# A change to a kernel

A Trainium2 kernel in Tile for eight cores. Each change is traced through the code before it is run; then its result is given, and at the end why.

## The inputs

From the reference program:

~~~python
kernel_name = 'mk_macaron_d1_jaxref_r4_2dcbd9'
~~~

The reference program's inputs, by name, type and shape, before any split over the cores:

~~~text
L0_attn_x: bfloat16 [8, 512, 512]
L0_attn_Wq: bfloat16 [512, 1024]
L0_attn_Wk: bfloat16 [512, 256]
L0_attn_Wv: bfloat16 [512, 128]
L0_attn_Wo: bfloat16 [512, 512]
L0_attn_lq1: bfloat16 [16, 32]
L0_attn_lq2: bfloat16 [16, 32]
L0_attn_lk1: bfloat16 [16, 32]
L0_attn_lk2: bfloat16 [16, 32]
L0_attn_rms_w: bfloat16 [32]
L0_ffn_router_w: bfloat16 [512, 16]
L0_ffn_router_b: bfloat16 [16]
L0_ffn_expert_w: bfloat16 [512, 512]
L0_ffn_expert_b: bfloat16 [512]
~~~

## The kernel

This version passes the check below. Parts that the changes do not touch are left out, as marked.

~~~python
import contextlib
import numpy as np
import ml_dtypes
import concourse.tile as tile
import concourse.bass as bass
from concourse import mybir
from concourse.libnrt import PhysicalAddress, get_dma_mask_from_physical, logical_to_physical_core_id
F32 = mybir.dt.float32
F16 = mybir.dt.float16
BF16 = mybir.dt.bfloat16
I32 = mybir.dt.int32
ALU = mybir.AluOpType
ACTF = mybir.ActivationFunctionType
AX = mybir.AxisListType
# ... lines 15 to 21 left out
def _consts():
    p = np.arange(128)
    ident = np.eye(128, dtype=np.float32)
    sel32 = (p[:, None] % 32 == p[None, :] % 32).astype(np.float32)
    m32 = np.where(np.arange(32)[None, :] > (p[:, None] % 32), NEG, 0.0).astype(np.float32)
    ones = np.ones((128, 128), np.float32)
# ... lines 28 to 33 left out
    rope = np.zeros((128, 4, 2, 64), np.float32)
    for t in range(4):
        for q in range(128):
            ang = np.float32(128 * t + q) * np.broadcast_to(theta, (2, 2, 16))
            rope[q, t, 0] = np.cos(ang).reshape(-1)
            rope[q, t, 1] = (np.sin(ang) * sign).reshape(-1)
    rope = rope.reshape(128, 512).astype(np.float16)
# ... lines 41 to 43 left out
    k16 = np.arange(16)
    selr = np.zeros((128, 256), np.float32)
    for r2 in range(2):
        for k in range(16):
            R, e = k // 2, k % 2
            selr[k, r2 * 128:(r2 + 1) * 128] = ((e_ == e) & (part * 2 + r2 == R))
    blk = (e_[:, None] == e_[None, :]).astype(np.float32)
    oht = (thr[:, None] == k16[None, :]).astype(np.float32)
    ohe = (e_[:, None] == np.arange(2)[None, :]).astype(np.float32)
    pick = np.zeros((128, 128), np.float32)
    pick[0, :] = 1
    pick[64, :] = 1
    lamsel = np.zeros((128, 128), np.float32)
    lamoh = np.zeros((128, 4), np.float32)
    for h in range(16):
# ... lines 59 to 65 stand in the diff
    for r in range(7):
        ci[:, r] = thr.astype(np.int64) << (26 - 4 * r)
    return cb, rope, cf, cs, ci, c16
def kernel(tc, ins, outs):
# ... lines 70 to 80 left out
    with contextlib.ExitStack() as es:
        P1 = es.enter_context(tc.sbuf_pool(name="persist", bufs=1))
        W = es.enter_context(tc.sbuf_pool(name="work", bufs=2))
        W4 = es.enter_context(tc.sbuf_pool(name="work4", bufs=4))
        PE_ = es.enter_context(tc.psum_pool(name="pse", bufs=4))
        PD = es.enter_context(tc.psum_pool(name="psd", bufs=2))
        PM = es.enter_context(tc.psum_pool(name="psm", bufs=1))
# ... lines 88 to 98 left out
        nc.scalar.activation(warm[:, 1:2], warm[:, 0:1], ACTF.Exp)
        nc.sync.dma_start(out=cb[:, 128:256], in_=cb_d[:, 128:256])
        cf = P1.tile([128, cf_np.shape[1]], F32, name="cf")
        nc.sync.dma_start(out=cf[:], in_=cf_d[:])
# ... lines 103 to 106 left out
        nc.sync.dma_start(out=Wkv[:, :, 384:400], in_=ins["L0_ffn_router_w"].rearrange("(c p) n -> p c n", p=128))
        nc.sync.dma_start(out=Wkv[:, :, 0:256], in_=ins["L0_attn_Wk"].rearrange("(c p) n -> p c n", p=128))
        nc.sync.dma_start(out=Wkv[:, :, 256:384], in_=ins["L0_attn_Wv"].rearrange("(c p) n -> p c n", p=128))
        rope = P1.tile([128, 4, 2, 64], F16, name="rope")
        nc.sync.dma_start(out=rope[:], in_=rope_d[:].rearrange("p (t s n) -> p t s n", t=4, s=2))
        We_t = P1.tile([128, 4096], BF16, name="We", tag="We")
        We = We_t[:, 0:2048].rearrange("p (c n) -> p c n", c=4)
        nc.sync.dma_start(out=We, in_=ins["L0_ffn_expert_w"].rearrange("(c p) n -> p c n", p=128))
        be = P1.tile([1, 512], BF16, name="be")
        nc.sync.dma_start(out=be[:], in_=ins["L0_ffn_expert_b"].rearrange("(o n) -> o n", o=1))
        cs = P1.tile([16, 388], F32, name="cs")
# ... lines 118 to 120 left out
        c16 = P1.tile([128, 144], F16, name="c16")
# ... lines 122 to 124 left out
        for i, nm in enumerate(["lq1", "lk1", "lq2", "lk2"]):
# ... lines 126 to 132 left out
        ident = cb[:, 0:128]
        ones = cb[:, 128:256]
# ... lines 135 to 146 stand in the diff
        ident16 = c16[:, 16:144]
        state = {}
        def weight_prep():
            csr_ps = PM.tile([128, 16], F32, name="csr_ps", tag="mm")
            for c in range(4):
                nc.tensor.matmul(csr_ps[:], ones, rw[:, c, :], start=(c == 0), stop=(c == 3))
            rb_ps = PM.tile([128, 16], F32, name="rb_ps", tag="mm")
            nc.tensor.matmul(rb_ps[:], ones[0:1, :], rb[:], start=True, stop=True)
# ... lines 155 to 159 left out
        def attn_prep():
            vt = P1.tile([128, 4, 4, 33], BF16, name="vt")
            nc.gpsimd.memset(vt[:], 1.0)
            kz = P1.tile([128, 4, 2, 512], F16, name="kz")
            nc.gpsimd.memset(kz[:], 0.0)
            state.update(kz=kz, vt=vt)
# ... lines 166 to 190 left out
        def stats(tag):
# ... lines 192 to 195 left out
            rstd = P1.tile([128, 4], F32, name="rstd" + tag)
# ... lines 197 to 210 left out
        class FFN:
# ... lines 212 to 217 left out
            def pre_steps(self, t, l0):
# ... lines 219 to 234 left out
                yield
                nc.vector.tensor_copy(self.ST[:, t * 128:(t + 1) * 128], stp)
            def normed(self, t):
                nc.gpsimd.tensor_scalar(out=self.xn[:, t, :], in0=self.x[:, t, :], scalar1=self.mv[:, t, 0:1], scalar2=self.rstd[:, t:t + 1], op0=ALU.subtract, op1=ALU.mult)
            def turned(self, t):
                tr(self.xn[:, t, :], self.xT, t)
            def expert(self, t):
                u = PE_.tile([128, 512], F32, name="u", tag="en")
                for c in range(4):
                    nc.tensor.matmul(u[:], self.xT[:, c, t * 128:(t + 1) * 128], We[:, c, :], start=(c == 0), stop=False)
                nc.tensor.matmul(u[:], ones[0:1, :], be[:], start=False, stop=True)
                nc.scalar.mul(self.y[:, t, :], u[:], 0.5)
            def exchange(self):
                self.recv = P1.tile([16, 512], F32, name="recv" + self.tag, tag="recv")
                with tc.collective(replica_groups=RG, shared_outs=[self.recv[:]], sems=1) as cc:
                    (sem,) = cc.sems
                    inc = cc.remote_dma_broadcast_einops(self.recv[:], self.ST[:], remote_sem=sem, rearrange="R (S e) t -> S (R e) t")
                    cc.wait_inc(sem, inc, acquire=[self.recv[:]])
            def select(self, fill=lambda where: None):
                tag, recv = self.tag, self.recv
                vps = [PE_.tile([128, 512], F32, name="vps%d" % i, tag="en")[:] for i in range(2)]
                for r2 in range(2):
                    nc.tensor.matmul(vps[r2], selr[0:16, r2 * 128:(r2 + 1) * 128], recv[:], start=True, stop=True)
                vals_t = P1.tile([128, 1024], F32, name="vals" + tag, tag="vals")
# ... lines 259 to 264 stand in the diff
                bs_i = P1.tile([128, NR], I32, name="bs_i" + tag)
                nc.vector.memset(lo_i[:, 0:1], 0)
                for r in range(NR):
                    s = 26 - 4 * r
                    th = ci[:, 0:1] if r == 0 else thr_i[:, r:r + 1]
                    junk = P1.tile([128, 1024], BF16, name="junk")
                    cnt = W.tile([128, 1], F16, name="cnt")
                    nc.vector.tensor_scalar(out=junk[:], in0=vals, scalar1=th.bitcast(F32), scalar2=0.0,
                                            op0=ALU.is_ge, op1=ALU.add, accum_out=cnt[:])
                    tot = PM.tile([128, 16], F32, name="tot", tag="mm")
                    for e in range(2):
                        pe = slice(64 * e, 64 * e + 64)
                        nc.tensor.matmul(tot[pe, :], cnt[pe, 0:1].broadcast_to([64, 64]), c16[pe, 0:16], start=True, stop=True)
                    if r + 1 < NR:
                        nc.vector.tensor_tensor(out=bs_i[:, r:r + 1], in0=lo_i[:, r:r + 1], in1=ci[:, r + 1:r + 2], op=ALU.bitwise_or)
                    fill(r)
# ... lines 281 to 283 left out
                    nc.vector.tensor_scalar(out=j2[:, 1:16], in0=tot[:, 1:16], scalar1=255.5, scalar2=float(2 ** 23 if big else 2 ** (23 - s)),
                                            op0=ALU.is_ge, op1=ALU.add, accum_out=idx[:])
# ... lines 286 to 291 left out
                nc.vector.tensor_scalar(out=tsel[:], in0=ohe, scalar1=lo_i[:, NR:NR + 1].bitcast(F32), scalar2=None, op0=ALU.mult)
                tps = PM.tile([128, 2], F32, name="tps", tag="mm")
                nc.tensor.matmul(tps[:], pick, tsel[:], start=True, stop=True)
# ... lines 295 to 297 left out
                with tc.collective(replica_groups=RG, shared_outs=[tall[:]], sems=1) as cc:
                    (sem,) = cc.sems
                    inc = cc.remote_dma_broadcast_einops(tall[:], tmine[:], remote_sem=sem, repeat="R p f -> S p R f")
                    cc.wait_inc(sem, inc, acquire=[tall[:]])
                fill("wait")
# ... lines 303 to 312 left out
        st, mv, rstd = f1.st, f1.mv, f1.rstd
        xrT = P1.tile([128, 4, 512], BF16, name="xrT", tag="xrT")
        lg = PM.tile([128, 4, 16], F32, name="lg1", tag="at")
        vxe = P1.tile([128, 4], F32, name="vxe")
        stdx = P1.tile([128, 4], F32, name="stdx")
# ... lines 318 to 332 left out
        def keep_warm(n):
            wps = PD.tile([128, 512], F32, name="wps", tag="dT")
            for i in range(n):
                nc.tensor.matmul(wps[:], ident, x_sb[:, i % 4, :], start=True, stop=True)
        keep_warm(7)
        def b16(ap):
            return ap.unsqueeze(2).broadcast_to([128, 4, 16])
        xn = P1.tile([128, 4, 512], BF16, name="xn1", tag="x1a")
        def norm(eng, t):
            eng.tensor_scalar(out=xn[:, t, :], in0=x_sb[:, t, :], scalar1=mv[:, t, 0:1], scalar2=rstd[:, t:t + 1], op0=ALU.subtract, op1=ALU.mult)
        l1 = W.tile([128, 4, 16], F32, name="l1a")
        nc.vector.tensor_tensor(out=l1[:], in0=csr[:].unsqueeze(1).broadcast_to([128, 4, 16]), in1=b16(mv[:, :, 0]), op=ALU.mult)
        nc.vector.tensor_tensor(out=l1[:], in0=lg[:], in1=l1[:], op=ALU.add)
        nc.vector.tensor_tensor(out=l1[:], in0=l1[:], in1=b16(rstd[:]), op=ALU.mult)
        nc.vector.tensor_tensor(out=l1[:], in0=l1[:], in1=rbb[:].unsqueeze(1).broadcast_to([128, 4, 16]), op=ALU.add)
        mx = W.tile([128, 4], F32, name="mx4")
        nc.vector.tensor_reduce(out=mx[:], in_=l1[:], axis=AX.X, op=ALU.max)
        nc.vector.tensor_tensor(out=l1[:], in0=l1[:], in1=b16(mx[:]), op=ALU.subtract)
        nc.scalar.activation(f1.Sx[:], l1[:], ACTF.Exp)
        lgr = P1.tile([128, 4, 16], F32, name="lgr")
        nc.scalar.copy(lgr[:], lg[:])
        norm(nc.vector, 0)
        sm = W.tile([128, 4], F32, name="sm4")
        nc.vector.tensor_reduce(out=sm[:], in_=f1.Sx[:], axis=AX.X, op=ALU.add)
# ... lines 357 to 359 left out
        for t in range(4):
            nc.tensor.transpose(stp[:, t, :], f1.Sx[:, t, :], identf)
        sv = stp[:].rearrange("e t n -> e (t n)")
        nc.vector.tensor_copy(f1.ST[:, 0:256], sv[:, 0:256])
        nc.scalar.copy(f1.ST[:, 256:512], sv[:, 256:512])
        f1.exchange()
        xnT = P1.tile([128, 4, 512], BF16, name="xnT")
        ycT = P1.tile([128, 4, 512], BF16, name="ycT", tag="xrT")
        AB = P1.tile([128, 2, 4, 1408], F16, name="AB", tag="AB")
        y1 = P1.tile([128, 4, 512], F32, name="y1", tag="y")
        cov = P1.tile([128, 4], F32, name="cov")
        yr = P1.tile([128, 4, 16], F32, name="yr")
        sy = P1.tile([128, 2, 4], F32, name="sy")
        my = P1.tile([128, 4], F32, name="my")
        def tr(src, dst, t):
            tp = PD.tile([128, 4, 128], BF16, name="tpf", tag="dT")
            for c in range(4):
                nc.tensor.transpose(tp[:, c, :], src[:, c * 128:(c + 1) * 128], ident)
            nc.scalar.copy(dst[:, :, t * 128:(t + 1) * 128], tp[:])
        for t in range(1, 4):
            norm(nc.vector, t)
# ... lines 381 to 386 stand in the diff
            T = ycT if part else xnT
            if ci == 0:
                Rs[part, t] = W.tile([128, 20, 64], F16, name="R", bufs=3)
            R = Rs[part, t]
            ps = PE_.tile([128, 512], F32, name="pj", tag="en")
            wn = 400 if ci == 2 else 512
            for c in range(4):
                wt = Wkv[:, c, 0:wn] if ci == 2 else Wq[:, c, 512 * ci:512 * ci + 512]
                nc.tensor.matmul(ps[:, 0:wn], T[:, c, t * 128:(t + 1) * 128], wt, start=(c == 0), stop=(c == 3))
            if ci < 2:
                nc.scalar.copy(R[:, 8 * ci:8 * ci + 8, :].rearrange("p h (a w i) -> p (h a) w i", a=2, w=2),
                               ps[:].rearrange("p (m i w) -> p m w i", i=16, w=2))
            else:
                nc.scalar.mul(R[:, 16:20, :].rearrange("p h (a w i) -> p (h a) w i", a=2, w=2),
                              ps[:, 0:256].rearrange("p (m i w) -> p m w i", i=16, w=2), float(1.0 / np.sqrt(D)))
                nc.scalar.copy(AB[:, part, t, 1280:1408], ps[:, 256:384])
                if part:
                    nc.scalar.copy(yr[:, t, :], ps[:, 384:400])
# ... lines 405 to 410 left out
        def rope1(part, t):
            T1 = W.tile([128, 20, 64], F16, name="T1", bufs=3)
            T2 = W.tile([128, 20, 64], F16, name="T2", bufs=3)
            Ts[part, t] = T1, T2
            nc.vector.tensor_tensor(out=T1[:], in0=Rs[part, t][:], in1=rope[:, t, 0, :].unsqueeze(1).broadcast_to([128, 20, 64]), op=ALU.mult)
        def rope2(part, t):
            R = Rs.pop((part, t))
            T1, T2 = Ts.pop((part, t))
            sin = rope[:, t, 1, :].rearrange("p (a w i) -> p a w i", a=2, w=2)
            for w in range(2):
                nc.vector.tensor_tensor(out=half(T2[:], w), in0=half(R[:], 1 - w), in1=sin[:, :, w, :].unsqueeze(1).broadcast_to([128, 20, 2, 16]), op=ALU.mult)
            eng = nc.vector if (part, t) == (1, 3) else nc.gpsimd
            for a in range(2):
                eng.tensor_tensor(out=AB[:, part, t, 0:1024].rearrange("p (a h g e) -> p a g h e", a=2, h=4, g=4)[:, a], in0=q4(T1[:], a), in1=q4(T2[:], a), op=ALU.add)
            eng.tensor_tensor(out=AB[:, part, t, 1024:1280].rearrange("p (a g e) -> p g a e", a=2, g=4), in0=k4(T1[:]), in1=k4(T2[:]), op=ALU.add)
        def expert1(t):
            u = PD.tile([128, 512], F32, name="u1", tag="dT")
            for c in range(4):
                nc.tensor.matmul(u[:], xnT[:, c, t * 128:(t + 1) * 128], We[:, c, :], start=(c == 0), stop=False)
            nc.tensor.matmul(u[:], ones[0:1, :], be[:], start=False, stop=True)
            nc.scalar.activation(y1[:, t, :], u[:], ACTF.Copy, scale=0.5, accum_out=sy[:, 0, t:t + 1])
            sqj = W.tile([128, 512], BF16, name="sqj")
            nc.scalar.activation(sqj[:], u[:], ACTF.Square, scale=0.5, accum_out=sy[:, 1, t:t + 1])
        def centre(t):
            nc.vector.tensor_scalar(out=my[:, t:t + 1], in0=sy[:, 0, t:t + 1], scalar1=1.0 / 512, scalar2=None, op0=ALU.mult)
            ycs[t] = W.tile([128, 512], BF16, name="yc", bufs=4)
            nc.vector.tensor_scalar(out=ycs[t][:], in0=y1[:, t, :], scalar1=my[:, t:t + 1], scalar2=None, op0=ALU.subtract)
        def covar(t):
            cvj = W.tile([128, 512], BF16, name="cvj")
            nc.vector.tensor_tensor_reduce(out=cvj[:], in0=xn[:, t, :], in1=ycs[t][:], scale=1.0, scalar=0.0, op0=ALU.mult, op1=ALU.add, accum_out=cov[:, t:t + 1])
        peq, dvq, done = [], [], set()
        def P(name, need, f, *a):
            peq.append((name, need, f, a))
        def V(name, need, f, *a):
            dvq.append((name, need, f, a))
        def pA(t):
            for i in range(3):
                P("A%d%d" % (t, i), None, proj, 0, t, i)
        def pC(t):
            P("c%d" % t, "yc%d" % t, lambda: tr(ycs[t][:], ycT, t))
        def pB(t):
            for i in range(3):
                P("B%d%d" % (t, i), None, proj, 1, t, i)
        def pU(t):
            P("U%d" % t, None, expert1, t)
        def vR(p, t):
            V("R%d%d" % (p, t), "AB"[p] + "%d2" % t, rope1, p, t)
            V("S%d%d" % (p, t), None, rope2, p, t)
        def vA(t):
            vR(0, t)
        def vB(t):
            vR(1, t)
        def vY(t):
# ... lines 464 to 472 stand in the diff
            if need and need not in done:
                return False
            dvq.pop(0)
            f(*a)
            done.add(name)
            return True
        def run_p():
            name, need, f, a = peq[0]
            while need and need not in done:
                if not run_v():
                    raise RuntimeError(name)
            peq.pop(0)
            f(*a)
            done.add(name)
        def lagged(k):
# ... lines 488 to 490 left out
            if need and (need not in done or need in recent[-k:]):
# ... lines 492 to 494 left out
        def beat(npe, ndv, lag=1):
            for _ in range(npe):
                if peq:
                    recent.append(peq[0][0])
                    run_p()
                    if peq and peq[0][0][0] == "c" and peq[0][1] in done:
                        run_p()
            for _ in range(ndv):
                lagged(lag)
        def fill(where):
            if where == "wait":
                while peq:
# ... lines 507 to 521 stand in the diff
        nc.gpsimd.tensor_scalar(out=sqm[:], in0=sy[:, 1, :], scalar1=1.0 / 512, scalar2=None, op0=ALU.mult)
        nc.gpsimd.tensor_tensor(out=vy[:], in0=sqm[:], in1=vy[:], op=ALU.subtract)
        nc.vector.tensor_tensor(out=cov[:], in0=cov[:], in1=stdx[:], op=ALU.mult)
# ... lines 525 to 527 left out
        nc.vector.tensor_tensor(out=al[:, 0, :], in0=al[:, 0, :], in1=cov[:], op=ALU.add)
        nc.vector.tensor_tensor(out=al[:, 0, :], in0=al[:, 0, :], in1=f1.w[:], op=ALU.mult)
        nc.vector.tensor_tensor(out=al[:, 0, :], in0=al[:, 0, :], in1=vxe[:], op=ALU.add)
        nc.gpsimd.tensor_tensor(out=al[:, 0, :], in0=al[:, 0, :], in1=mhalf[:, 0:4], op=ALU.pow)
        nc.vector.tensor_tensor(out=al[:, 1, :], in0=al[:, 0, :], in1=stdx[:], op=ALU.mult)
        nc.vector.tensor_tensor(out=al[:, 2, :], in0=al[:, 0, :], in1=f1.w[:], op=ALU.mult)
        qT = P1.tile([128, 2, 16, 4, 32], F16, name="qT")
        kz, vt, lam = state["kz"], state["vt"], state["lam"]
        dgx = P1.tile([128, 4, 2, 128], F16, name="dgx")
# ... lines 537 to 563 stand in the diff
        Wor = P1.tile([128, 4, 16], BF16, name="Wor")
        def router_side():
            nb = W.tile([128, 4, 16], F32, name="nb")
            for t in range(4):
                nc.vector.scalar_tensor_tensor(out=nb[:, t, :], in0=csr[:], scalar=my[:, t:t + 1], in1=yr[:, t, :], op0=ALU.mult, op1=ALU.subtract)
            for t in range(4):
                nc.vector.scalar_tensor_tensor(out=nbase[:, t, :], in0=nb[:, t, :], scalar=f1.w[:, t:t + 1], in1=lgr[:, t, :], op0=ALU.mult, op1=ALU.subtract)
            yield
            for h in range(4):
                tp = PM.tile([128, 4, 128], BF16, name="tpw", tag="mm")
                for c in range(4):
                    nc.tensor.transpose(tp[:, c, :], Wo[:, h, 128 * c:128 * c + 128], ident)
                yield
                nc.vector.tensor_copy(WoT[:, h], tp[:])
                yield
            wps = PM.tile([128, 4, 16], F32, name="wor_ps", tag="mm")
            for h in range(4):
                for c in range(4):
                    nc.tensor.matmul(wps[:, h, :], WoT[:, h, c, :], rw[:, c, :], start=(c == 0), stop=(c == 3))
            yield
            nc.vector.tensor_copy(Wor[:], wps[:])
        def residual():
            for t in range(4):
                nc.gpsimd.tensor_scalar(out=x1[:, t, :], in0=y1[:, t, :], scalar1=f1.w[:, t:t + 1], scalar2=None, op0=ALU.mult)
                yield
                nc.gpsimd.tensor_tensor(out=x1[:, t, :], in0=x1[:, t, :], in1=x_sb[:, t, :], op=ALU.add)
                yield
        x2 = P1.tile([128, 4, 512], F32, name="x2", tag="Wq")
        Z2all = P1.tile([128, 16, 4], F32, name="Z2all")
        Zall = P1.tile([128, 16, 4, 2], F32, name="Zall")
        lamc = state["lamc"]
        f2 = FFN("f2")
        J = {}
        atb = PM.tile([128, 512], F32, name="atb", tag="at")
        slots = [0]
        def att_view():
            slots[0] ^= 1
            o = 132 * slots[0]
            return atb[:, o:o + 132].rearrange("p (g d) -> p g d", g=4)
        eeb = P1.tile([128, 16384], BF16, name="eeb", tag="big")
        ees = P1.tile([128, 8192], BF16, name="ees", tag="AB")
        order = [15, 7, 14, 6, 13, 5, 4, 12, 3, 11, 2, 10, 1, 0, 9, 8]
        order_small = [j for j in order if j < 8]
        def ee_view(j):
            if j >= 8:
                o = ((15 - j) % 4) * 4096
                return eeb[:, o:o + 4096].rearrange("p (g a n) -> p g a n", g=4, a=2)
            o = (order_small.index(j) % 4) * 2048
            return ees[:, o:o + 2048].rearrange("p (g a n) -> p g a n", g=4, a=2)
# ... lines 613 to 673 stand in the diff
                    cs = slice(128 * ch, 128 * ch + 128)
                    nc.tensor.matmul(dT[:, i, ch, :], ee[:, g, 0, cs], dg[:, g, :], start=True, stop=False)
# ... lines 676 to 682 stand in the diff
            PT = d["PT%d" % gs[0]]
            if gs[0] == 0:
                d["att"] = att_view()
            for i, g in enumerate(gs):
                for ch in range(nch):
                    nc.tensor.matmul(d["att"][:, g, :], PT[:, i, ch, :], vt[:, ch, g, :], start=(ch == 0), stop=(ch == nch - 1))
        def slow1(j, g):
            n = 32 * (j + 1)
            if g == 0:
                J[j] = dict(nmx=W4.tile([128, 4, 2], F32, name="nmx"), Z=W4.tile([128, 4, 2], F32, name="Z"), ee=[])
            d = J[j]
            if g == 0:
                d["eej"] = ee_view(j)
            ee = d["eej"][:, g]
            tiles = [PE_.tile([128, 512], F32, name="en", tag="en")[:, 0:n] for a in range(2)]
            for a in range(2):
                nc.tensor.matmul(tiles[a], qT[:, a, j, :, :].rearrange("p h q -> p (h q)"), kz[:, g, a, 0:n], start=True, stop=False)
                nc.tensor.matmul(tiles[a][:, n - 32:n], ident, m32, start=False, stop=True)
            for a in range(2):
                nc.vector.tensor_reduce(out=d["nmx"][:, g, a:a + 1], in_=tiles[a], axis=AX.X, op=ALU.max, negate=True)
            for a in range(2):
                nc.scalar.activation(ee[:, a, 0:n], tiles[a], ACTF.Exp, bias=d["nmx"][:, g, a:a + 1], scale=1.0, accum_out=d["Z"][:, g, a:a + 1])
            nc.gpsimd.tensor_tensor(out=ee[:, 0, n - 32:n], in0=ee[:, 0, n - 32:n], in1=m32f, op=ALU.add)
            d["ee"].append(ee)
        def slow_small(j):
            d = J[j]
            Z = d["Z"]
            d["rz"] = rz = W4.tile([128, 4, 2], F32, name="rz")
# ... lines 711 to 717 left out
        def slow2(j, g):
            d = J[j]
            n = 32 * (j + 1)
            nch = (n + 127) // 128
            npad = nch * 128
            gi = g % 2
            if gi == 0:
                d["dT"] = PD.tile([128, 2, 4, 128], BF16, name="dT", tag="dT")
                d["PT"] = W.tile([128, 2, 4, 128], BF16, name="PTs", tag="R", bufs=3)
            dT, PT, ee, M, rz = d["dT"], d["PT"], d["ee"][g], d["M"], d["rz"]
            dd = W.tile([128, 512], BF16, name="dd", tag="T1", bufs=3)
            e1c = W.tile([128, 512], BF16, name="e1c", tag="T1", bufs=3)
            (nc.gpsimd if j < 8 else nc.vector).tensor_scalar(out=e1c[:, 0:n], in0=ee[:, 1, 0:n], scalar1=d["c"][:, g:g + 1], scalar2=None, op0=ALU.mult)
            nc.vector.tensor_tensor(out=dd[:, 0:n], in0=ee[:, 0, 0:n], in1=e1c[:, 0:n], op=ALU.subtract)
            nc.vector.tensor_reduce(out=M[:, g:g + 1], in_=dd[:, 0:n], axis=AX.X, op=ALU.max)
            dn = W.tile([128, 512], BF16, name="dn", tag="T2", bufs=3)
            if npad > n:
                nc.gpsimd.memset(dn[:, n:npad], NEG)
            nc.vector.tensor_scalar(out=dn[:, 0:n], in0=dd[:, 0:n], scalar1=M[:, g:g + 1], scalar2=rz[:, g, 0:1], op0=ALU.subtract, op1=ALU.mult)
            for ch in range(nch):
                nc.tensor.transpose(dT[:, gi, ch, :], dn[:, ch * 128:(ch + 1) * 128], ident)
            if gi == 1:
                nc.scalar.activation(PT[:, :, 0:nch, :], dT[:, :, 0:nch, :], ACTF.Exp)
                for k in range(2):
                    gg = g - 1 + k
# ... lines 743 to 777 stand in the diff
            yield
            aTs = W.tile([128, 4, 4, 32], BF16, name="aTs", tag="yc", bufs=4)
            nc.vector.tensor_scalar(out=aTs[:].rearrange("p h j q -> p j h q"), in0=aT[:], scalar1=state["rmsws"][:], scalar2=None, op0=ALU.mult)
            yield
# ... lines 782 to 787 left out
            yield
            l0 = W.tile([128, 16], F32, name="l0")
            nc.vector.tensor_tensor(out=l0[:], in0=lg2, in1=nbase[:, t, :], op=ALU.subtract)
            nc.vector.tensor_tensor(out=x2[:, t, :], in0=op[:], in1=x1[:, t, :], op=ALU.add)
            yield
# ... lines 793 to 843 stand in the diff
        nc.vector.tensor_scalar(out=ok1[:], in0=zf, scalar1=1e-30, scalar2=None, op0=ALU.is_ge)
        okc = W.tile([128, 2], F32, name="okc")
        nc.vector.tensor_scalar(out=zf, in0=zf, scalar1=1e30, scalar2=None, op0=ALU.is_le)
        nc.vector.tensor_tensor(out=ok1[:], in0=ok1[:], in1=zf, op=ALU.mult)
        nc.vector.tensor_reduce(out=okc[:, 0:1], in_=ok1[:], axis=AX.X, op=ALU.add)
        z2v = Z2all[:]
# ... lines 850 to 853 left out
        nc.vector.tensor_reduce(out=okc[:, 1:2], in_=ok2[:, 0], axis=AX.XY, op=ALU.add)
        okp = PM.tile([1, 2], F32, name="okp", tag="mm")
        nc.tensor.matmul(okp[:], onecol, okc[:], start=True, stop=True)
        oks = W.tile([1, 1], F32, name="oks")
        nc.vector.tensor_reduce(out=oks[:], in_=okp[:], axis=AX.X, op=ALU.add)
# ... lines 859 to 861 left out
        with tc.If(badr == 1):
            for j in range(17):
                for g in range(4):
                    if j < 16:
                        slow1(j, g)
# ... lines 867 to 873 stand in the diff
        manual = contextlib.ExitStack()
        manual.enter_context(tc.manual_schedule(engines={ET.PE, ET.Activation, ET.DVE, ET.Pool}))
        f2.exchange()
        f2.y = P1.tile([128, 4, 512], F32, name="yf2", tag="AB")
        f2.x = x2
        f2.xn = P1.tile([128, 4, 512], BF16, name="xn2", tag="x1a")
        f2.xT = P1.tile([128, 4, 512], BF16, name="xnT2", tag="xrT")
# ... lines 881 to 887 stand in the diff
            if r < 4:
                f2.turned(r)
# ... lines 890 to 893 left out
        for t in range(4):
            nc.vector.scalar_tensor_tensor(out=x3[:, t, :], in0=f2.y[:, t, :], scalar=f2.w[:, t:t + 1], in1=x2[:, t, :], op0=ALU.mult, op1=ALU.add)
# ... lines 896 to 914 left out
~~~

## The check

Each version is built for the chip and then run in the instruction-level simulator with its race detector on. The run must end, and the outputs must be finite and agree with the reference within bounds. A version can fail by a data race, a semaphore race, a deadlock, NaN or inf, wrong values, a read of memory that it has not written, or a refusal by the build. The simulator fills memory that was never written with NaN and refuses most reads of bytes that still belong to an earlier tile. Tile gives a tile its slot at its first write; tiles of one tag take their slots in the order in which the code first writes them, while other ready work may be reordered; a deadlock over slots is found when the kernel is built.

## Change 1, to the kernel above

~~~diff
--- before.py
+++ after.py
@@ -59,7 +59,7 @@
         lamsel[h, :] = (p // 32 == h % 4)
         lamoh[h, h // 4] = 1
     m32f = m32
-    cf = np.concatenate([np.full((128, 4), -0.5, np.float32), ident, ohe, pick, m32f, np.ones((128, 1), np.float32)], axis=1).astype(np.float32)
+    cf = np.concatenate([np.full((128, 16), -0.5, np.float32), ident, ohe, pick, m32f, np.ones((128, 1), np.float32)], axis=1).astype(np.float32)
     cs = np.concatenate([selr, lamsel, lamoh], axis=1)[0:16].astype(np.float32)
     c16 = np.concatenate([oht, ident], axis=1).astype(np.float16)
     ci = np.zeros((128, 8), np.int32)
@@ -135,12 +135,13 @@
         sel32 = cb[:, 256:384]
         m32 = cb[:, 384:416]
         mk = cb[:, 416:928].rearrange("p (j k) -> p j k", j=4)
-        onecol = cf[:, 294:295]
+        onecol = cf[:, 306:307]
         mhalf = cf[:, 0:4]
-        identf = cf[:, 4:132]
-        ohe = cf[:, 132:134]
-        pick = cf[:, 134:262]
-        m32f = cf[:, 262:294]
+        mhalf16 = cf[:, 0:16]
+        identf = cf[:, 16:144]
+        ohe = cf[:, 144:146]
+        pick = cf[:, 146:274]
+        m32f = cf[:, 274:306]
         selr = cs[:, 0:256]
         lamsel = cs[:, 256:384]
         lamoh = cs[:, 384:388]
@@ -259,6 +260,7 @@
                 nc.vector.tensor_copy(vals_t[:, 0:512], vps[0])
                 nc.scalar.copy(vals_t[:, 512:1024], vps[1])
                 vals = vals_t[:]
+                fill("vps")
                 NR = 6
                 lo_i = P1.tile([128, NR + 1], I32, name="lo_i" + tag)
                 thr_i = P1.tile([128, NR], I32, name="thr_i" + tag)
@@ -381,6 +383,7 @@
         for t in range(4):
             tr(xn[:, t, :], xnT, t)
         keep_warm(3)
+        nc.gpsimd.tensor_tensor(out=stdx[:], in0=vxe[:], in1=rstd[:], op=ALU.mult)
         attn_prep()
         Rs, Ts, ycs = {}, {}, {}
         def proj(part, t, ci):
@@ -464,9 +467,9 @@
             V("yc%d" % t, "U%d" % t, centre, t)
         def vC(t):
             V("cv%d" % t, "U%d" % t, covar, t)
-        for f, a in ((pA, 0), (pA, 1), (pU, 0), (pU, 1), (pU, 2), (pC, 0), (pU, 3), (pC, 1), (pA, 2), (pC, 2), (pB, 0), (pC, 3), (pA, 3), (pB, 1), (pB, 2), (pB, 3)):
+        for f, a in ((pA, 0), (pA, 1), (pU, 0), (pU, 1), (pA, 2), (pU, 2), (pC, 0), (pC, 1), (pA, 3), (pU, 3), (pB, 0), (pC, 2), (pB, 1), (pC, 3), (pB, 2), (pB, 3)):
             f(a)
-        for f, a in ((vA, 0), (vA, 1), (vY, 0), (vY, 1), (vY, 2), (vY, 3), (vA, 2), (vC, 0), (vB, 0), (vC, 1), (vA, 3), (vC, 2), (vB, 1), (vC, 3), (vB, 2), (vB, 3)):
+        for f, a in ((vA, 0), (vA, 1), (vY, 0), (vY, 1), (vA, 2), (vC, 0), (vY, 2), (vA, 3), (vC, 1), (vY, 3), (vB, 0), (vC, 2), (vB, 1), (vC, 3), (vB, 2), (vB, 3)):
             f(a)
         def run_v():
             name, need, f, a = dvq[0]
@@ -507,15 +510,17 @@
                     beat(1, 1)
                 while dvq:
                     run_v()
+                keep_warm(8)
+            elif where == "vps":
+                beat(3, 1, 1)
             else:
                 next(lams, None)
                 beat(2, 2, 2)
-        while peq[0][0] != "U2":
+        while peq[0][0] != "A20":
             beat(1, 1)
         lams = lambda_steps()
         next(lams)
         f1.select(fill)
-        nc.gpsimd.tensor_tensor(out=stdx[:], in0=vxe[:], in1=rstd[:], op=ALU.mult)
         vy = P1.tile([128, 4], F32, name="vy")
         nc.gpsimd.tensor_tensor(out=vy[:], in0=my[:], in1=my[:], op=ALU.mult)
         sqm = P1.tile([128, 4], F32, name="sqm")
@@ -537,27 +542,49 @@
         for t in range(4):
             for i in range(2):
                 nc.vector.tensor_scalar(out=dgx[:, t, i, :], in0=ident16, scalar1=al[:, 1 + i, t:t + 1], scalar2=None, op0=ALU.mult)
-        def combine(t):
+        def combine_k(t):
             ps = PE_.tile([128, 2, 128], F32, name="ck", tag="en")
             for a in range(2):
                 for i in range(2):
                     nc.tensor.matmul(ps[:, a, :], AB[:, i, t, 1024 + 128 * a:1152 + 128 * a], dgx[:, t, i, :], start=(i == 0), stop=(i == 1))
             for g in range(4):
                 pg = slice(32 * g, 32 * g + 32)
-                nc.scalar.copy(kz[pg, g, :, 128 * t:128 * t + 128], ps[pg, :, :])
-            for a in range(2):
-                ps = PE_.tile([128, 4, 128], F32, name="cq", tag="en")
-                for h in range(4):
-                    o = 512 * a + 128 * h
-                    for i in range(2):
-                        nc.tensor.matmul(ps[:, h, :], AB[:, i, t, o:o + 128], dgx[:, t, i, :], start=(i == 0), stop=(i == 1))
-                nc.vector.tensor_copy(qT[:, a, 4 * t:4 * t + 4, :, :], ps[:].rearrange("p h (j q) -> p j h q", q=32))
-            ps = PE_.tile([128, 128], F32, name="cv", tag="en")
-            for i in range(2):
-                nc.tensor.matmul(ps[:], dgx[:, t, i, :], AB[:, i, t, 1280:1408], start=(i == 0), stop=(i == 1))
-            nc.scalar.copy(vt[:, t, :, 0:32], ps[:].rearrange("p (g d) -> p g d", g=4))
+                dst = kz[pg, g, :, 128 * t:128 * t + 128]
+                if t % 2:
+                    nc.vector.tensor_copy(dst, ps[pg, :, :])
+                else:
+                    nc.scalar.copy(dst, ps[pg, :, :])
+        def combine_q(t, a, pool, tag):
+            ps = pool.tile([128, 4, 128], F32, name="cq", tag=tag)
+            for h in range(4):
+                o = 512 * a + 128 * h
+                for i in range(2):
+                    nc.tensor.matmul(ps[:, h, :], AB[:, i, t, o:o + 128], dgx[:, t, i, :], start=(i == 0), stop=(i == 1))
+            dst = qT[:, a, 4 * t:4 * t + 4, :, :]
+            src = ps[:].rearrange("p h (j q) -> p j h q", q=32)
+            if a:
+                nc.scalar.copy(dst, src)
+            else:
+                nc.vector.tensor_copy(dst, src)
+        def combine_v():
+            ps = PD.tile([128, 4, 128], F32, name="cv", tag="dT")
+            for t in range(4):
+                for i in range(2):
+                    nc.tensor.matmul(ps[:, t, :], dgx[:, t, i, :], AB[:, i, t, 1280:1408], start=(i == 0), stop=(i == 1))
+            nc.scalar.copy(vt[:, :, :, 0:32], ps[:].rearrange("p t (g d) -> p t g d", g=4))
         for t in range(4):
-            combine(t)
+            combine_k(t)
+        for a in range(2):
+            combine_q(3, a, PE_, "en")
+        def combine_rest():
+            for t in (1, None, 2, 0):
+                if t is None:
+                    combine_v()
+                    yield
+                else:
+                    for a in range(2):
+                        combine_q(t, a, PD, "dT")
+                        yield
         x1 = y1
         nbase = P1.tile([128, 4, 16], F32, name="nbase")
         WoT = P1.tile([128, 4, 4, 128], BF16, name="WoT", tag="xrT")
@@ -613,61 +640,74 @@
         def units(j):
             k = 4 if j < 4 else 2 if j < 8 else 1
             return [list(range(g, g + k)) for g in range(0, 4, k)]
-        def s1(j, gs):
+        def s1a(j, gs):
             n = 32 * (j + 1)
             k = len(gs)
-            g0 = gs[0]
-            if g0 == 0:
+            if gs[0] == 0:
                 J[j] = dict(nmx=W4.tile([128, 4, 2], F32, name="nmxf", bufs=8), ee=ee_view(j))
-            d = J[j]
-            ee = d["ee"]
-            if g0 == 0 and n % 128:
-                nc.gpsimd.memset(ee[:, :, :, n:128 * ((n + 127) // 128)], 0.0)
-            en = []
+                if n % 128:
+                    nc.gpsimd.memset(J[j]["ee"][:, :, :, n:128 * ((n + 127) // 128)], 0.0)
+            d = J[j]
+            d["en%d" % gs[0]] = en = []
             for a in range(2):
                 e = PE_.tile([128, k, 512 // k], F32, name="en", tag="en")
                 for i, g in enumerate(gs):
                     nc.tensor.matmul(e[:, i, 0:n], qT[:, a, j, :, :].rearrange("p h q -> p (h q)"), kz[:, g, a, 0:n], start=True, stop=False)
                     nc.tensor.matmul(e[:, i, n - 32:n], ident, m32, start=False, stop=True)
                 en.append(e)
+        def s1max(j, gs):
+            d = J[j]
+            n = 32 * (j + 1)
+            g0, k = gs[0], len(gs)
             for a, m in ((0, min(n, 64)), (1, n)):
-                nc.vector.tensor_reduce(out=d["nmx"][:, g0:g0 + k, a], in_=en[a][:, :, 0:m], axis=AX.X, op=ALU.max, negate=True)
+                nc.vector.tensor_reduce(out=d["nmx"][:, g0:g0 + k, a], in_=d["en%d" % g0][a][:, :, 0:m], axis=AX.X, op=ALU.max, negate=True)
+                yield
+        def s1b(j, gs):
+            d = J[j]
+            n = 32 * (j + 1)
+            en = d["en%d" % gs[0]]
             for a in range(2):
                 for i, g in enumerate(gs):
-                    nc.scalar.activation(ee[:, g, a, 0:n], en[a][:, i, 0:n], ACTF.Exp, bias=d["nmx"][:, g, a:a + 1], scale=1.0, accum_out=Zall[:, j, g, a:a + 1])
+                    nc.scalar.activation(d["ee"][:, g, a, 0:n], en[a][:, i, 0:n], ACTF.Exp, bias=d["nmx"][:, g, a:a + 1], scale=1.0, accum_out=Zall[:, j, g, a:a + 1])
         def small(j):
             d = J[j]
             ee = d["ee"]
             d["rz"] = rz = W4.tile([128, 4, 2], F32, name="rzf", bufs=8)
             nc.vector.reciprocal(rz[:], Zall[:, j, :, :])
+            yield
             nc.vector.tensor_tensor(out=rz[:], in0=lamc[:], in1=rz[:], op=ALU.mult)
+            es = W.tile([128, 4, 2, 32], F32, name="es")
+            nc.gpsimd.tensor_tensor(out=es[:], in0=ee[:, :, :, 0:32], in1=rz[:].unsqueeze(3).broadcast_to([128, 4, 2, 32]), op=ALU.mult)
+            ds = W.tile([128, 4, 32], F32, name="ds")
+            nc.gpsimd.tensor_tensor(out=ds[:], in0=es[:, :, 0, :], in1=es[:, :, 1, :], op=ALU.add)
+            if j == 0:
+                nc.gpsimd.tensor_tensor(out=ds[:], in0=ds[:], in1=m32f.unsqueeze(1).broadcast_to([128, 4, 32]), op=ALU.add)
             d["dg"] = dg = W4.tile([128, 4, 128], BF16, name="dg")
-            for g in range(4):
-                nc.gpsimd.tensor_scalar(out=dg[:, g, :], in0=ident, scalar1=rz[:, g, 0:1], scalar2=None, op0=ALU.mult)
-            es = W.tile([128, 4, 2, 32], F32, name="es")
-            nc.vector.tensor_tensor(out=es[:], in0=ee[:, :, :, 0:32], in1=rz[:].unsqueeze(3).broadcast_to([128, 4, 2, 32]), op=ALU.mult)
-            ds = W.tile([128, 4, 32], F32, name="ds")
-            nc.vector.tensor_tensor(out=ds[:], in0=es[:, :, 0, :], in1=es[:, :, 1, :], op=ALU.add)
-            if j == 0:
-                nc.vector.tensor_tensor(out=ds[:], in0=ds[:], in1=m32f.unsqueeze(1).broadcast_to([128, 4, 32]), op=ALU.add)
+            nc.gpsimd.tensor_tensor(out=dg[:], in0=ident.unsqueeze(1).broadcast_to([128, 4, 128]), in1=rz[:, :, 0:1].broadcast_to([128, 4, 128]), op=ALU.mult)
+            yield
+            yield "lag"
             d["nM"] = nM = W4.tile([128, 4], F32, name="nMf", bufs=8)
             nc.vector.tensor_reduce(out=nM[:], in_=ds[:], axis=AX.X, op=ALU.max, negate=True)
+            yield
             nc.vector.scalar_tensor_tensor(out=nM[:], in0=rz[:, :, 1], scalar=-1.0, in1=nM[:], op0=ALU.mult, op1=ALU.min)
+            ready.extend((j, u) for u in units(j))
+            yield
         def prep_t(j, gs):
             d = J[j]
             n = 32 * (j + 1)
             npad = 128 * ((n + 127) // 128)
             k = len(gs)
             d["t%d" % gs[0]] = t_ = W4.tile([128, k, 512 // k], BF16, name="t_")
+            wait_s2.append((j, gs))
             for i, g in enumerate(gs):
                 nc.vector.tensor_scalar(out=t_[:, i, 0:npad], in0=d["ee"][:, g, 1, 0:npad], scalar1=d["rz"][:, g, 1:2], scalar2=d["nM"][:, g:g + 1], op0=ALU.mult, op1=ALU.add)
+                yield
         def s2(j, gs):
             d = J[j]
             nch = (j + 4) // 4
             k = len(gs)
             ee, dg, t_ = d["ee"], d["dg"], d["t%d" % gs[0]]
-            dT = PD.tile([128, k, 4 // k, 128], F32, name="dT", tag="dT")
-            d["PT%d" % gs[0]] = PT = W4.tile([128, k, 4 // k, 128], BF16, name="PT")
+            d["dT"] = dT = PD.tile([128, k, 4 // k, 128], F32, name="dT", tag="dT")
             for i, g in enumerate(gs):
                 for ch in range(nch):
                     last = ch == nch - 1
@@ -676,7 +716,12 @@
                     nc.tensor.matmul(dT[:, i, ch, :], t_[:, i, cs], ident, start=False, stop=not last)
                     if last:
                         nc.tensor.matmul(dT[:, i, ch, :], mk[:, j % 4, :], ident, start=False, stop=True)
-            nc.scalar.activation(PT[:, :, 0:nch, :], dT[:, :, 0:nch, :], ACTF.Exp)
+        def s2a(j, gs):
+            d = J[j]
+            nch = (j + 4) // 4
+            k = len(gs)
+            d["PT%d" % gs[0]] = PT = W4.tile([128, k, 4 // k, 128], BF16, name="PT")
+            nc.scalar.activation(PT[:, :, 0:nch, :], d["dT"][:, :, 0:nch, :], ACTF.Exp)
         def s2b(j, gs):
             d = J[j]
             nch = (j + 4) // 4
@@ -743,35 +788,34 @@
                     for ch in range(nch):
                         nc.tensor.matmul(d["att"][:, gg, :], PT[:, k, ch, :], vt[:, ch, gg, :], start=(ch == 0), stop=(ch == nch - 1))
         T = {}
-        def s3(j):
+        def gather_att(j):
             t = j // 4
-            av_t = W4.tile([128, 4, 33], F32, name="av")
-            av = av_t[:]
-            nc.vector.tensor_copy(av, J[j]["att"])
-            nc.gpsimd.tensor_copy(Z2all[:, j, :], av[:, :, 32])
+            if t not in T:
+                T[t] = [W.tile([128, 4, 4, 33], F32, name="av"), 0]
+            T[t][1] += 1
+            nc.vector.tensor_copy(T[t][0][:, j % 4], J[j]["att"])
             del J[j]
-            if t not in T:
-                T[t] = [W.tile([128, 4, 4, 32], BF16, name="an"), 0]
-            T[t][1] += 1
-            done = T[t][1] == 4
-            an = T[t][0]
-            yield
-            sq = W4.tile([128, 4, 32], F32, name="sq")
-            nc.gpsimd.tensor_tensor(out=sq[:], in0=av[:, :, 0:32], in1=av[:, :, 0:32], op=ALU.mult)
-            z2 = W4.tile([128, 4], F32, name="z2")
+            return s3(t) if T[t][1] == 4 else None
+        def s3(t, eng=None):
+            eng = eng or nc.gpsimd
+            av = T.pop(t)[0][:].rearrange("p j g d -> p (j g) d")
+            nc.gpsimd.tensor_copy(Z2all[:, 4 * t:4 * t + 4, :].rearrange("p j g -> p (j g)"), av[:, :, 32])
+            sq = W.tile([128, 16, 32], F32, name="sq")
+            eng.tensor_tensor(out=sq[:], in0=av[:, :, 0:32], in1=av[:, :, 0:32], op=ALU.mult)
+            z2 = W.tile([128, 16], F32, name="z2")
             nc.vector.scalar_tensor_tensor(out=z2[:], in0=av[:, :, 32], scalar=1e-8, in1=av[:, :, 32], op0=ALU.mult, op1=ALU.mult)
             yield
-            ss = W4.tile([128, 4], F32, name="ss")
+            yield
+            ss = W.tile([128, 16], F32, name="ss")
             nc.vector.tensor_reduce(out=ss[:], in_=sq[:], axis=AX.X, op=ALU.add)
+            yield
             nc.vector.scalar_tensor_tensor(out=ss[:], in0=ss[:], scalar=1.0 / 32, in1=z2[:], op0=ALU.mult, op1=ALU.add)
-            yield
-            nc.gpsimd.tensor_tensor(out=ss[:], in0=ss[:], in1=mhalf[:, 0:4], op=ALU.pow)
-            yield
-            nc.vector.tensor_tensor(out=an[:, j % 4], in0=av[:, :, 0:32], in1=ss[:].unsqueeze(2).broadcast_to([128, 4, 32]), op=ALU.mult)
-            if not done:
-                return
-            del T[t]
-            yield "heavy"
+            nc.gpsimd.tensor_tensor(out=ss[:], in0=ss[:], in1=mhalf16, op=ALU.pow)
+            yield
+            yield
+            an = W.tile([128, 4, 4, 32], BF16, name="an")
+            nc.vector.tensor_tensor(out=an[:].rearrange("p j g d -> p (j g) d"), in0=av[:, :, 0:32], in1=ss[:].unsqueeze(2).broadcast_to([128, 16, 32]), op=ALU.mult)
+            yield
             aT = PM.tile([128, 4, 4, 32], BF16, name="aT", tag="mm")
             for jj in range(4):
                 nc.tensor.transpose(aT[:, jj, :, :].rearrange("p h q -> p (h q)"), an[:, jj, :, :].rearrange("p g d -> p (g d)"), ident)
@@ -793,51 +837,58 @@
             f2.sf(t, x2[:, t, :])
             yield
             yield from f2.pre_steps(t, l0[:])
-        wait_small, wait_s2, wait_av, tails, heavy = [], [], [], [], []
-        def slot(k=1):
-            if wait_s2:
-                jg = wait_s2.pop(0)
-                s2(*jg)
-            else:
-                jg = None
-            if wait_av:
-                j, gs = wait_av.pop(0)
-                s2b(j, gs)
-                if gs[-1] == 3:
-                    tails.append(s3(j))
-                    next(tails[-1])
-            if jg:
-                wait_av.append(jg)
-            if wait_small and wait_small[0][1] <= 0:
-                j = wait_small.pop(0)[0]
-                small(j)
-                wait_s2.extend((j, u) for u in units(j))
-            for w in wait_small:
-                w[1] -= 1
-            if wait_s2:
-                prep_t(*wait_s2[0])
-            for tl in list(tails):
-                if tl in heavy:
-                    continue
-                r = next(tl, "end")
-                if r is not None:
-                    tails.remove(tl)
-                if r == "heavy":
-                    heavy.append(tl)
-            for _ in range(max(k, min(len(heavy), 2))):
-                if heavy and next(heavy[0], "end") == "end":
-                    heavy.pop(0)
-        side, side2 = residual(), router_side()
-        for j in order:
-            for u in units(j):
-                s1(j, u)
-                slot()
-                next(side, None)
-                next(side2, None)
-                if u[-1] == 3:
-                    wait_small.append([j, 0])
-        while wait_small or wait_s2 or wait_av or tails or heavy:
-            slot(2)
+        ready, wait_s2, wait_av, smalls, heavy = [], [], [], [], []
+        sides = [combine_rest(), router_side(), residual()]
+        def slot(nxt, cur):
+            s2u = wait_s2.pop(0) if wait_s2 else None
+            if s2u:
+                s2(*s2u)
+            if nxt:
+                s1a(*nxt)
+            if cur:
+                s1b(*cur)
+            if s2u:
+                s2a(*s2u)
+            avu = wait_av.pop(0) if wait_av else None
+            if avu:
+                s2b(*avu)
+            lanes = []
+            if nxt:
+                lanes.append(s1max(*nxt))
+            if avu and avu[1][-1] == 3:
+                h = gather_att(avu[0])
+                if h:
+                    heavy.append(h)
+            lanes += smalls
+            if ready and len(wait_s2) < 2:
+                lanes.append(prep_t(*ready.pop(0)))
+            for sd in list(sides):
+                if next(sd, "end") == "end":
+                    sides.remove(sd)
+            left = 1 if nxt else 3
+            while lanes or (heavy and left):
+                for ln in list(lanes):
+                    r = next(ln, "end")
+                    if r == "end" and ln in smalls:
+                        smalls.remove(ln)
+                    if r is not None:
+                        lanes.remove(ln)
+                if heavy and left:
+                    left -= 1
+                    if next(heavy[0], "end") == "end":
+                        heavy.pop(0)
+            if cur and cur[1][-1] == 3:
+                smalls.append(small(cur[0]))
+            if s2u:
+                wait_av.append(s2u)
+        todo = [(j, u) for j in order for u in units(j)]
+        s1a(*todo[0])
+        for _ in s1max(*todo[0]):
+            pass
+        for i, u in enumerate(todo):
+            slot(todo[i + 1] if i + 1 < len(todo) else None, u)
+        while smalls or ready or wait_s2 or wait_av or heavy:
+            slot(None, None)
         manual.close()
         ok1 = W.tile([128, 128], F32, name="ok1")
         zf = Zall[:].rearrange("p a b c -> p (a b c)")
@@ -867,7 +918,7 @@
                     if j > 0:
                         slow2(j - 1, g)
                 if j > 0:
-                    for _ in s3(j - 1):
+                    for _ in gather_att(j - 1) or ():
                         pass
                 if j < 16:
                     slow_small(j)
@@ -881,7 +932,7 @@
         for t in range(2):
             f2.normed(t)
         def fill2(r):
-            if r == "wait":
+            if r in ("wait", "vps"):
                 return
             if r < 2:
                 f2.normed(r + 2)
~~~

### Trace

Step 1. What each hunk alters.
- `_consts`: the -0.5 block of `cf` widens from 4 to 16 columns.
- Views: `onecol`, `identf`, `ohe`, `pick`, `m32f` move, and `mhalf16` is new.
- `select`: gains `fill("vps")` after the two copies from `vps`.
- `stdx`: its multiply on Pool moves from after `f1.select` to before `attn_prep()`.
- Queues: `peq` and `dvq` get a new order; the loop stops at "A20"; "wait" adds `keep_warm(8)` (tag "dT").
- `combine` splits into `combine_k`, `combine_q`, `combine_v`; `combine_rest` becomes a generator using "dT" banks. They touch AB, kz, qT, vt.
- `s1` becomes `s1a`, `s1max`, `s1b`; `small` and `prep_t` become generators; `s2` loses its Exp to `s2a`.
- `s3` now works once per four j, through `gather_att` and a larger "av".
- `slot` and the driver loop are rewritten.
- The slow path calls `gather_att`; `fill2` ignores "vps".

Step 2. Do the constant offsets agree? 16 + 128 = 144, +2 = 146, +128 = 274, +32 = 306, +1 = 307. The views use 16:144, 144:146, 146:274, 274:306 and 306:307. The tile is sized by `cf_np.shape[1]`, so every view names its own columns.

Step 3. Moved `stdx`. It reads `vxe` and `rstd`, whose writers lie in left-out lines. `norm(nc.vector, 0)` already reads `rstd` earlier than the new place. The `vxe` writer is not printed, so no fault can be rested on it. The first printed use of the result, `in1=stdx[:]` on `cov`, comes after `f1.select`.

Step 4. Work queues. Is `fill("vps")` able to ask for something not queued? The loop stops with A20 at the head. `beat(3, 1, 1)` emits A20, A21, A22 in turn. In `dvq` R02 needs "A22", and `run_p` runs `run_v` when a "c" item lacks its yc. yc0 needs "U0", already emitted. c2 needs yc2, which needs U2, placed before c2 in the new order. c3 needs yc3, which needs U3, again earlier. No `RuntimeError` follows. "wait" empties both queues, so all proj and rope writes into AB are emitted before the combines.

Step 5. `combine_k` and the early `combine_q(3, a)`. Each takes one "en" bank and one engine evacuates it, DVE or ACT. All four kz column blocks exist before the loop. qT for t = 3 exists for j = 12 to 15. Both copies read PSUM and write fp16 into SBUF, which is legal for either engine.

Step 6. Is qT for t = 1 ready for j = 7? `units(15)` gives four units, todo[0] to todo[3]; `units(7)` gives two, todo[4] and todo[5]. Slot i emits `s1a(todo[i+1])`, and then one step of each side. `combine_rest` runs as follows:
- slot 0: q(1,0); slot 1: q(1,1); slot 2: `combine_v`
- slot 3: q(2,0); slot 4: q(2,1); slot 5: q(0,0); slot 6: q(0,1)

`s1a(7, [0, 1])` is emitted in slot 3, after both t = 1 copies. j = 3 and j = 11 come far later. Every qT read has its writer ahead of it.

Step 7. What else owns the bytes that these delayed steps read? `combine_q` reads `AB[:, i, t, o:o + 128]`. AB is `P1.tile([128, 2, 4, 1408], F16, name="AB", tag="AB")`, with P1 at `bufs=1`. The attention buffer is `ees = P1.tile([128, 8192], BF16, name="ees", tag="AB")`: same pool, same tag, one slot. So ees obtains its slot only after the last access to AB, which is now q(0,1) in slot 6. Formerly all `combine(t)` calls stood before the loop.

Step 8. When is ees first written? `ee_view(j)` returns ees for j < 8. For j = 7, n = 256 and `n % 128` is 0, so `s1a` does no memset. The first write is `s1b(7, [0, 1])` in slot 4, an ACT Exp into `d["ee"]`. ACT must therefore hold that Exp until PE finishes q(0,1), emitted two slots later.

Step 9. Can PE reach slot 6 meanwhile? "en" has `bufs=4`, and each unit takes two tiles.
- Slot 3: `s1a(todo[4])` takes two; slot 4: `s1a(todo[5])` takes the other two after todo[3]'s Exps in slot 3 free theirs.
- Slot 4: `s1b(todo[4])` on ACT waits for ees.
- Slot 5: `s1a(todo[6])`, j = 14, needs two "en" banks. All four belong to todo[4] and todo[5]. Those of todo[4] are freed only by its Exps, and those of todo[5] by later Exps on ACT.
- The PE work of q(0,0) in slot 5 and q(0,1) in slot 6 follows `s1a(todo[6])`.

The cycle is: Exp of todo[4] waits for AB's release; the release waits for q(0,1); q(0,1) stands behind `s1a(todo[6])` on PE; that waits for the Exp of todo[4].

Step 10. Could reordering break the cycle, with PE running q(0,0) and q(0,1) first? `manual.close()` stands right after the drain loop, so a manual schedule is in force over this loop. Its opening is left out, but the later one names PE, Activation, DVE and Pool. In that order PE and ACT keep program order. The Trainium skill's PSUM page says that ScalarE's queue is strict FIFO and that matmuls start and complete in program order, so the chip offers no escape either. ACT has a second block: the copy of q(2,1), with a = 1, sits behind the held Exp.

Step 11. Remaining places. `router_side` shares the single "mm" bank with aT, but it ends near slot 11, and the first `s3` needs four finished j of one t, much later. `combine_rest` evacuates each "dT" tile within its own step. `s2a` follows `s2` in the same slot. `gather_att` fills all four j before `s3` reads av; the slow path goes through j in order and consumes `gather_att(j - 1) or ()`. `mhalf16` matches the [128, 16] `ss`.

Step 12. Weighing. The constants, queues and qT order hold. The fault is the single slot of tag "AB": ees is wanted in slot 4 while AB is read through slot 6, with PE stopped in slot 5 by the four "en" banks. It follows from program order alone, before any value is compared, and slot deadlocks are found at the build. The forecast is a deadlock, resting on the manual order covering PE and ACT.

Verdict before the run: it deadlocks (chance of passing: 6 in 100).

### Result

The version deadlocked.

~~~text
concourse.bass_interp.DeadlockException: Deadlock detected!
Tile ees_850 (needed by I-979, InstActivation from kernel.py::671) is waiting for a slot of tag 'AB' of pool 'persist' (bufs=1); all of that tag's slots are held by AB_279.
Tile en_1008 (needed by I-1009, InstMatmult from kernel.py::655) is waiting for a slot of tag 'en' (without tag= or offset=, a tile's tag is its name) of pool 'pse' (bufs=4); all of that tag's slots are held by en_939, en_944, en_969, en_974.
If the tiles on a line above must be live at the same time, raise bufs= for their tag or give some of them another tag.
Core 0, ins I-980, InstActivation from kernel.py::671 deadlocked waiting for instruction I-979, InstActivation from kernel.py::671 to start in instruction I-980
Core 0, ins I-981, InstActivation from kernel.py::671 deadlocked waiting for instruction I-980, InstActivation from kernel.py::671 to start in instruction I-981
Core 0, ins I-992, InstTensorCopy from kernel.py::566 deadlocked waiting for instruction I-982, InstActivation from kernel.py::671 to start in instruction I-992
Core 0, ins I-1010, InstMatmult from kernel.py::656 deadlocked waiting for instruction I-1009, InstMatmult from kernel.py::655 to start in instruction I-1010
Core 0, ins I-1012, InstMatmult from kernel.py::655 deadlocked waiting for instruction I-1009, InstMatmult from kernel.py::655 to start in instruction I-1012
Core 0, ins I-1012, InstMatmult from kernel.py::655 deadlocked waiting for instruction I-1010, InstMatmult from kernel.py::656 to start in instruction I-1012
Core 0, ins I-1013, InstMatmult from kernel.py::656 deadlocked waiting for instruction I-1012, InstMatmult from kernel.py::655 to start in instruction I-1013
Core 0, ins I-1014, InstActivation from kernel.py::671 deadlocked waiting for instruction I-992, InstTensorCopy from
~~~

## Trying a fix

Steps 7 to 9 found it: ees_850 waits on AB_279, en_1008 on four held banks; the message is cut. The last AB read must precede slot 4. The same slip hides in "av": `gather_att(3)` in slot 32 needs a third tile before t = 1's `an` read.

~~~diff
--- before.py
+++ after.py
@@ -585,5 +585,5 @@
                     for a in range(2):
                         combine_q(t, a, PD, "dT")
-                        yield
+                    yield
         x1 = y1
         nbase = P1.tile([128, 4, 16], F32, name="nbase")
@@ -792,5 +792,5 @@
             t = j // 4
             if t not in T:
-                T[t] = [W.tile([128, 4, 4, 33], F32, name="av"), 0]
+                T[t] = [W.tile([128, 4, 4, 33], F32, name="av", bufs=3), 0]
             T[t][1] += 1
             nc.vector.tensor_copy(T[t][0][:, j % 4], J[j]["att"])
@@ -801,5 +801,5 @@
             av = T.pop(t)[0][:].rearrange("p j g d -> p (j g) d")
             nc.gpsimd.tensor_copy(Z2all[:, 4 * t:4 * t + 4, :].rearrange("p j g -> p (j g)"), av[:, :, 32])
-            sq = W.tile([128, 16, 32], F32, name="sq")
+            sq = W.tile([128, 16, 32], F32, name="sq", tag="sqt", bufs=1)
             eng.tensor_tensor(out=sq[:], in0=av[:, :, 0:32], in1=av[:, :, 0:32], op=ALU.mult)
             z2 = W.tile([128, 16], F32, name="z2")
@@ -814,5 +814,5 @@
             yield
             yield
-            an = W.tile([128, 4, 4, 32], BF16, name="an")
+            an = W.tile([128, 4, 4, 32], BF16, name="an", bufs=1)
             nc.vector.tensor_tensor(out=an[:].rearrange("p j g d -> p (j g) d"), in0=av[:, :, 0:32], in1=ss[:].unsqueeze(2).broadcast_to([128, 16, 32]), op=ALU.mult)
             yield
~~~

One yield per t puts q(0,1) in slot 3, before the Exp of j = 7. Three "av" tiles cover t = 3, 1 and 0; t = 2, in slot 36, takes the tile freed in slot 32. The extra 2112 bytes are repaid by single "sq" (2048) and "an" (1024) tiles, which `heavy` uses serially. The left-out tag of `op` is the main risk: an "en" bank held across slots would block `s1a`. Chance of passing: 70 in 100.

The patched version passed the check.

The run passed, so the cycle over "AB" is gone and the build finds no deadlock; the patched version was not run on a chip. The patch cures the fault and gives up one step for each t, since the two `combine_q` calls of a t now share a step. "The last AB read must precede slot 4" is too strong: a read in slot 4 that PE reaches unaided would also do. No run tested the "av", "sq" and "an" lines alone.

## Why change 1 failed

The rule comes from the check's statement: a tile gets its slot at its first write. With `bufs=1` in `P1`, a second tile of tag "AB" has to wait until the last access to the first. Before the change the whole of `combine(t)` ran for all four t ahead of the loop, so no `AB` read was left when `ees` was first written.

The same rule bears on "av". Before the change each j took its own small tile. Now a tile lives from the first `gather_att` of its t to the `an` multiply of its `s3`, and `heavy` runs one step per slot while units remain. Counted from the code, t = 1 starts in slot 27 and reads for `an` in slot 32, after `gather_att(3)` on the same DVE queue; t = 3 still holds the other of two tiles. No run showed this second wait.

On a chip. The build stops while the instructions are being ordered, so no program exists and nothing reaches a chip.

The trace in hindsight. The forecast was right and by the real cause. Steps 7 to 9 decided it, and they hold.

Step 10 rested on the left-out opening of the manual schedule; the chain of instructions each waiting for the one before to start fits it. Its second block fits I-992, an `InstTensorCopy` held behind I-982, likely the copy of q(2,1). Step 3 left the `vxe` writer open; the patched version keeps the moved `stdx` line and passes.

Step 11 looked at what fills "av" before `s3` reads it, but did not count how many "av" tiles live at once against two buffers.

To carry over. When work is moved from before a loop into steps spread through it, list the tiles those steps still access and check whether another tile of the same tag is first written inside the loop before the last step, while all of the tag's `bufs` are held. Then check whether that last access can be issued at all while the writer waits, counting the free slots that the instructions in between need. Where a tile's life grows over several steps, count the live tiles of its tag against `bufs` too.
